# Convergence tolerance of the chunked recurrence, and timing of the vector engine's projection copies

A Trainium2 kernel in raw Bass, reviewed for correctness before it was run.

## The reference

~~~python
import numpy as np
import jax
import jax.numpy as jnp
def _softmax(x, axis=-1):
    return jax.nn.softmax(x, axis=axis)
def _gelu(x):
    return jax.nn.gelu(x, approximate=True)
def _silu(x):
    return jax.nn.silu(x)
def _sigmoid(x):
    return jax.nn.sigmoid(x)
def _layernorm(x, axis=-1, eps=1e-05):
    m = jnp.mean(x, axis=axis, keepdims=True)
    v = jnp.var(x, axis=axis, keepdims=True)
    return (x - m) / jnp.sqrt(v + eps)
def _scatter_add(tgt, idx, src, axis=0):
    return tgt.at[idx].add(src)
def _segment_sum(src, seg, n):
    return jax.ops.segment_sum(src, seg, n)
kernel_name = 'mk_prb_d1_jaxref_r8_68d156'
def setup_inputs(seed: int=0):
    np.random.seed(seed)
    _w = jnp.asarray
    def _L0_attn_setup():
        import jax, jax.numpy as jnp
        import numpy as np
        EPS = 1e-06
        def rms(z):
            return z / jnp.sqrt(jnp.mean(z * z, axis=-1, keepdims=True) + EPS)
        def polar_orthogonal(W, iters=12):
            X = W / (jnp.linalg.norm(W) + 1e-08)
            def body(X, _):
                Xn = 1.5 * X - 0.5 * (X @ X.T @ X)
                return (Xn, None)
            X, _ = jax.lax.scan(body, X, None, length=iters)
            return X
        def _reference_tuple_inner(x, Wq, Wv, Wc, identity, W_lh, W_rh):
            B, T, C = x.shape
            O_lh = polar_orthogonal(W_lh)
            O_rh = polar_orthogonal(W_rh)
            q = jnp.einsum('btc,dc->btd', x, Wq)
            v = jnp.einsum('btc,dc->btd', x, Wv)
            def step(h, q_t):
                h_new = rms(h @ O_lh.T + q_t @ O_rh.T)
                return (h_new, h_new)
            h0 = jnp.broadcast_to(identity, (B, C))
            _, qs = jax.lax.scan(step, h0, jnp.swapaxes(q, 0, 1))
            qs = jnp.swapaxes(qs, 0, 1)
            Y = jnp.einsum('btc,dc->btd', qs * v, Wc)
            return (Y, qs)
        key = jax.random.key(seed)
        ks = jax.random.split(key, 8)
        B, T, C = (4, 512, 128)
        s = 1.0 / np.sqrt(C)
        x = jax.random.normal(ks[0], (B, T, C), dtype=jnp.float32)
        Wq = jax.random.normal(ks[1], (C, C), dtype=jnp.float32) * s
        Wv = jax.random.normal(ks[2], (C, C), dtype=jnp.float32) * s
        Wc = jax.random.normal(ks[3], (C, C), dtype=jnp.float32) * s
        identity = jax.random.uniform(ks[4], (C,), dtype=jnp.float32)
        W_lh = jax.random.normal(ks[5], (C, C), dtype=jnp.float32) * s
        W_rh = jax.random.normal(ks[6], (C, C), dtype=jnp.float32) * s
        return {'x': x, 'Wq': Wq, 'Wv': Wv, 'Wc': Wc, 'identity': identity, 'W_lh': W_lh, 'W_rh': W_rh}
    _L0_attn_in = _L0_attn_setup()
    def _L0_ffn_setup():
        import jax, jax.numpy as jnp
        import numpy as np
        INPUT_SIZE = 128
        OUTPUT_SIZE = 128
        key = jax.random.key(seed)
        kx, kt, kp, ktn, kpn = jax.random.split(key, 5)
        x = jax.random.normal(kx, (8, 256, INPUT_SIZE), dtype=jnp.float32)
        theta = jax.random.normal(kt, (INPUT_SIZE, OUTPUT_SIZE), dtype=jnp.float32) * 0.02
        phi = jax.random.normal(kp, (INPUT_SIZE, OUTPUT_SIZE), dtype=jnp.float32) * 0.02
        theta_noise = jax.random.normal(ktn, (INPUT_SIZE, OUTPUT_SIZE), dtype=jnp.float32) * 0.01
        phi_noise = jax.random.normal(kpn, (INPUT_SIZE, OUTPUT_SIZE), dtype=jnp.float32) * 0.01
        return {'x': x, 'theta': theta, 'phi': phi, 'theta_noise': theta_noise, 'phi_noise': phi_noise}
    _L0_ffn_in = _L0_ffn_setup()
    _d = {'L0_attn_x': _L0_attn_in['x'], 'L0_attn_Wq': _L0_attn_in['Wq'], 'L0_attn_Wv': _L0_attn_in['Wv'], 'L0_attn_Wc': _L0_attn_in['Wc'], 'L0_attn_identity': _L0_attn_in['identity'], 'L0_attn_W_lh': _L0_attn_in['W_lh'], 'L0_attn_W_rh': _L0_attn_in['W_rh'], 'L0_ffn_theta': _L0_ffn_in['theta'], 'L0_ffn_phi': _L0_ffn_in['phi'], 'L0_ffn_theta_noise': _L0_ffn_in['theta_noise'], 'L0_ffn_phi_noise': _L0_ffn_in['phi_noise']}
    _x0 = _d['L0_attn_x']
    _d['L0_attn_x'] = jax.random.normal(jax.random.fold_in(jax.random.key(seed), 1), (8, 512, 128), dtype=_x0.dtype)
    del _x0
    return _d
def reference(L0_attn_x, L0_attn_Wq, L0_attn_Wv, L0_attn_Wc, L0_attn_identity, L0_attn_W_lh, L0_attn_W_rh, L0_ffn_theta, L0_ffn_phi, L0_ffn_theta_noise, L0_ffn_phi_noise):
    def _L0_attn_ref(x, Wq, Wv, Wc, identity, W_lh, W_rh):
        import jax, jax.numpy as jnp
        import numpy as np
        EPS = 1e-06
        def rms(z):
            return z / jnp.sqrt(jnp.mean(z * z, axis=-1, keepdims=True) + EPS)
        def polar_orthogonal(W, iters=12):
            X = W / (jnp.linalg.norm(W) + 1e-08)
            def body(X, _):
                Xn = 1.5 * X - 0.5 * (X @ X.T @ X)
                return (Xn, None)
            X, _ = jax.lax.scan(body, X, None, length=iters)
            return X
        def _reference_tuple_inner(x, Wq, Wv, Wc, identity, W_lh, W_rh):
            B, T, C = x.shape
            O_lh = polar_orthogonal(W_lh)
            O_rh = polar_orthogonal(W_rh)
            q = jnp.einsum('btc,dc->btd', x, Wq)
            v = jnp.einsum('btc,dc->btd', x, Wv)
            def step(h, q_t):
                h_new = rms(h @ O_lh.T + q_t @ O_rh.T)
                return (h_new, h_new)
            h0 = jnp.broadcast_to(identity, (B, C))
            _, qs = jax.lax.scan(step, h0, jnp.swapaxes(q, 0, 1))
            qs = jnp.swapaxes(qs, 0, 1)
            Y = jnp.einsum('btc,dc->btd', qs * v, Wc)
            return (Y, qs)
        return _reference_tuple_inner(x, Wq, Wv, Wc, identity, W_lh, W_rh)[0]
    def _L0_ffn_ref(x, theta, phi, theta_noise, phi_noise):
        import jax, jax.numpy as jnp
        import numpy as np
        INPUT_SIZE = 128
        OUTPUT_SIZE = 128
        real = jnp.einsum('bti,io->bto', x, jnp.cos(theta + theta_noise))
        imag = jnp.einsum('bti,io->bto', x, jnp.sin(phi + phi_noise))
        return jnp.sqrt(real * real + imag * imag)
    x = L0_attn_x
    xn = _layernorm(x, axis=-1)
    x = x + _L0_attn_ref(xn, L0_attn_Wq, L0_attn_Wv, L0_attn_Wc, L0_attn_identity, L0_attn_W_lh, L0_attn_W_rh) + _L0_ffn_ref(xn, L0_ffn_theta, L0_ffn_phi, L0_ffn_theta_noise, L0_ffn_phi_noise)
    return x
_drawn_inputs = setup_inputs
def setup_inputs(seed=0):
    import zlib
    import numpy as np
    out = dict(_drawn_inputs(seed))
    spreads = {}
    factors = {'L0_attn_identity': 4.661, 'L0_ffn_theta': 8.0, 'L0_ffn_theta_noise': 8.0}
    for name, (base, spread) in spreads.items():
        noise = np.random.default_rng([zlib.crc32(name.encode()), seed]).standard_normal(out[name].shape)
        drawn = base * np.exp(spread * noise) if base else spread * noise
        out[name] = jnp.asarray(drawn.astype(out[name].dtype))
    for name, factor in factors.items():
        out[name] = (out[name] * factor).astype(out[name].dtype)
    return out
~~~

## The kernel before

This version passed the check below.

~~~python
from contextlib import ExitStack
import math
import concourse.bass as bass
from concourse import mybir
ALU = mybir.AluOpType
ACT = mybir.ActivationFunctionType
F32 = mybir.dt.float32
I32 = mybir.dt.int32
BF16 = mybir.dt.bfloat16
AX = mybir.AxisListType
LN_EPS = 1e-5
RMS_EPS = 1e-6
NORM_EPS = 1e-8
POLAR_ITERS = 12
STEPS = 16
WARM = 4
TOL = 4e-6
FIRST = 4
GUESSES = WARM - 1
TWO_PI_A = 6.28125
TWO_PI_B = 0.0019350051879882812
TWO_PI_C = 2.0 * math.pi - TWO_PI_A - TWO_PI_B
ROUND = 12582912.0
SIN_MAX = 3.1415925
SIN_ITERS = 2
LN_ITER = 1
def bass_layer(nc, x, Wq, Wv, Wc, identity, W_lh, W_rh, theta, phi, theta_noise, phi_noise, out):
    B, T, C = x.shape
    P = C
    NCHUNK = T // STEPS
    GROUPS = B * NCHUNK // P
    GB = B // GROUPS
    TILES = GROUPS * STEPS
    GW = GROUPS * P
    BANK = 512
    BT = BANK // P
    BATCHES = TILES // BT
    XQ = 4
    QS = STEPS // XQ
    FFN_PASSES = 2
    FC = P // FFN_PASSES
    F0 = FIRST * GROUPS
    assert P == 128 and GROUPS == 2 and GB * NCHUNK == P and WARM == FFN_PASSES + 2 and F0 % BT == 0
    DVE_PROJ = [("u", t) for t in range(F0 + BT, TILES)] + [("u", t) for t in range(BT)]
    ACT_PROJ = [("u", t) for t in range(BT, F0)]
    V0 = TILES - F0 - len(ACT_PROJ)
    ACT_PROJ += [("v", t) for t in range(V0)]
    DVE_PROJ += [("v", t) for t in range(V0, TILES)]
    OUT_BATCHES = [(t, BT) for t in range(0, TILES - BT, BT)] + [(t, BT // 2) for t in range(TILES - BT, TILES, BT // 2)]
    BATCH_OF = [(b, t - first, n) for b, (first, n) in enumerate(OUT_BATCHES) for t in range(first, first + n)]
    ctx = ExitStack()
    with ctx:
        def sb(name, shape, dt=F32):
            return ctx.enter_context(nc.sbuf_tensor(name, shape, dt))
        def sem(name):
            return ctx.enter_context(nc.semaphore(name))
        bank = [ctx.enter_context(nc.psum_tensor(f"bank{i}", [P, BANK], F32)) for i in range(8)]
        X = sb("X", [P, GROUPS, STEPS, C])
        XN = sb("XN", [P, GROUPS, STEPS, C])
        XF = sb("XF", [P, GROUPS, STEPS, C])
        OUT = sb("OUT", [P, GROUPS, STEPS, C])
        XNT = sb("XNT", [P, STEPS * GW])
        UT = sb("UT", [P, STEPS * GW])
        VT = sb("VT", [P, STEPS * GW])
        WT = sb("WT", [P, STEPS * GW])
        RT = sb("RT", [P, STEPS * GW])
        EDGE = [sb(f"EDGE{g}", [P, GB, NCHUNK + 1]) for g in range(GROUPS)]
        EDGE_RI = [sb(f"EDGE_RI{g}", [P, GB, NCHUNK + 1]) for g in range(GROUPS)]
        START = [sb(f"START{g}", [P, P]) for g in range(GROUPS)]
        SQ = [sb(f"SQ{g}", [P, P]) for g in range(GROUPS)]
        MIX = [sb(f"MIX{g}", [P, P]) for g in range(GROUPS)]
        Q = [sb(f"Q{g}", [P, P]) for g in range(GROUPS)]
        SQ16 = [sb(f"SQ16_{g}", [P, P], BF16) for g in range(GROUPS)]
        Q16 = [sb(f"Q16_{g}", [P, P], BF16) for g in range(GROUPS)]
        MEAN16 = sb("MEAN16", [P, P], BF16)
        EPS_MEAN16 = sb("EPS_MEAN16", [P, P], BF16)
        ONES16 = sb("ONES16", [P, P], BF16)
        DIFF = [sb(f"DIFF{g}", [P, P]) for g in range(GROUPS)]
        STATS = sb("STATS", [P, TILES, 6])
        MV = sb("MV", [P, TILES, 2])
        SD = sb("SD", [P, TILES])
        RSTD = sb("RSTD", [P, TILES])
        SHIFT = sb("SHIFT", [P, TILES])
        WQ = sb("WQ", [P, P])
        WV = sb("WV", [P, P])
        WC = sb("WC", [P, P])
        WVT = sb("WVT", [P, P])
        WCT = sb("WCT", [P, P])
        MT = sb("MT", [P, P])
        WP = [sb(f"WP{m}", [P, P]) for m in range(2)]
        PX = [sb(f"PX{m}", [P, P]) for m in range(2)]
        PXT = [[sb(f"PXT{m}_{par}", [P, P]) for m in range(2)] for par in range(2)]
        PP = [sb(f"PP{m}", [P, P]) for m in range(2)]
        SSW = sb("SSW", [P, 2])
        NRM = sb("NRM", [P, 2])
        NRE = sb("NRE", [P, 2])
        NRI = sb("NRI", [P, 2])
        H0 = sb("H0", [P, 1])
        IDENT = sb("IDENT", [P, P])
        IDENT15 = sb("IDENT15", [P, P])
        ONES_WIDE = sb("ONES_WIDE", [P, BANK])
        ONES = ONES_WIDE[:, 0:P]
        MEAN = sb("MEAN", [P, P])
        EPS_MEAN = sb("EPS_MEAN", [P, P])
        EPS_LN = sb("EPS_LN", [P, 1])
        ANG = sb("ANG", [P, 2, P])
        NOISE = sb("NOISE", [P, 2, P])
        TURN = sb("TURN", [P, 2, P])
        CS = sb("CS", [P, FFN_PASSES, 2, FC])
        RPACK = [sb(f"RPACK{i}", [P, P]) for i in range(2)]
        FSQ = sb("FSQ", [P, 2, 2 * FC])
        FS = sb("FS", [P, 2, FC])
        FR = sb("FR", [P, 2, FC])
        PV = sb("PV", [P, 2, P])
        RINV = sb("RINV", [P, TILES])
        SAME = sb("SAME", [P, GROUPS])
        SAMES = sb("SAMES", [1, GROUPS])
        FLAG = sb("FLAG", [1, 2], I32)
        x_view = x.rearrange("(g b) (k j) c -> g (b k) j c", g=GROUPS, j=STEPS)
        out_view = out.rearrange("(g b) (k j) c -> g (b k) j c", g=GROUPS, j=STEPS)
        names = """wp_loaded w_loaded h0_loaded ang_loaded ones_ready consts_ready ident_ready id15_ready
            polar_ss polar_tot polar_nrm polar_inv polar_nre wp_transposed w_transposed wt_copied
            gram_done pp_done next_done px_copied pxt_copied
            stats_done mv_done sd_done rstd_done shift_done xn_dve xn_act xn_pool xt_done xt_copied mt_done mt_copied
            u_done u_copied v_done v_copied ang_sum turn_a turn_b turn_c turn_d cs_done
            ffn_done ffn_sq ffn_sum ffn_root xf_done h0_placed edge_init start_saved
            pv_done pack_init pack_done rt_done rinv_done y_done out_done
            same_r same_e same_d same_q same_done same_tot same_row flag_ready stored""".split()
        S = {n: sem(n) for n in names}
        x_loaded = [sem(f"x_loaded{q}") for q in range(XQ)]
        w_ready = [sem(f"w_ready{g}") for g in range(GROUPS)]
        y_ready = [sem(f"y_ready{g}") for g in range(GROUPS)]
        m_ready = [sem(f"m_ready{g}") for g in range(GROUPS)]
        sq_ready = [sem(f"sq_ready{g}") for g in range(GROUPS)]
        q_ready = [sem(f"q_ready{g}") for g in range(GROUPS)]
        s_ready = [sem(f"s_ready{g}") for g in range(GROUPS)]
        r_ready = [sem(f"r_ready{g}") for g in range(GROUPS)]
        ri_ready = [sem(f"ri_ready{g}") for g in range(GROUPS)]
        OT = PXT[POLAR_ITERS % 2]
        GRAM, NEXT, NEXTT, PRE = bank[0:2], bank[2:4], bank[4:6], bank[6:8]
        Y, SUM, SIDE, ROW_R = bank[0:2], bank[2:4], bank[4:6], bank[6:8]
        def cols(j, g):
            return slice(j * GW + g * P, j * GW + (g + 1) * P)
        def split(ap):
            return ap.rearrange("p (b k) -> p b k", b=GB)
        def edge_new(buf):
            return buf[:, :, 1:NCHUNK + 1]
        def edge_old(buf):
            return buf[:, :, 0:NCHUNK]
        def state(j, g):
            return edge_new(EDGE[g]) if j == STEPS - 1 else split(WT[:, cols(j, g)])
        def guess_start(j, g):
            return split(UT[:, cols(j, g)])
        LAGS = 7
        OUT_AT = (WARM - 1) * TILES
        def done(p, j):
            return p * STEPS + j - FIRST
        def passes(eng, one_pass):
            for p in range(WARM):
                one_pass(p, F0 if p == 0 else 0, p * TILES, 0)
        def more_passes(eng, one_pass):
            eng.wait_ge(S["flag_ready"], 1)
            more = eng.value_load(FLAG[0:1, 0:1], min_val=0, max_val=1)
            with eng.If(more > 0):
                with eng.Fori(WARM, NCHUNK - 1 + GUESSES) as p:
                    one_pass(p, 0, None, 0)
                one_pass(NCHUNK - 1 + GUESSES, 0, OUT_AT, 1)
            eng.end_ifs()
        def slots(n0, at):
            for n in range(n0, TILES + (LAGS if at == OUT_AT else 0)):
                yield n, *divmod(n, GROUPS)
        def side_slot(at, n):
            return -1 if at is None else at + n
        def guess(at):
            return at is not None and at < OUT_AT
        def low(at):
            return at is not None and at < 2 * TILES
        def ffn_item(slot):
            k = slot - TILES
            return k if 0 <= k < FFN_PASSES * TILES else None
        def out_item(slot, again):
            m = slot - OUT_AT
            return (m, again * TILES + m) if 0 <= m < TILES else (None, None)
        def batch(m, again):
            b, i, n = BATCH_OF[m]
            return again * len(OUT_BATCHES) + b, i, n
        def y_bank(b):
            return (SIDE[0], SIDE[1], ROW_R[1])[b % 3]
        def proj(kind):
            return (MT, UT) if kind == "u" else (WVT, VT)
        block = ctx.enter_context(nc.Block())
        @block.sync
        def _(sp):
            sp.dma_start(WP[0][:, :], W_lh).then_inc(S["wp_loaded"], 16)
            for q in range(XQ):
                for g in range(GROUPS):
                    sp.dma_start(X[:, g, q * QS:(q + 1) * QS, :],
                                 x_view[g, :, q * QS:(q + 1) * QS, :]).then_inc(x_loaded[q], 16)
                if q == 0:
                    for src, dst in ((Wv, WV), (Wc, WC), (Wq, WQ)):
                        sp.dma_start(dst[:, :], src).then_inc(S["w_loaded"], 16)
            def store(t):
                for j in range(QS, STEPS + 1, QS):
                    sp.wait_ge(S["out_done"], t * TILES + j * GROUPS)
                    for g in range(GROUPS):
                        sp.dma_start(out_view[g, :, j - QS:j, :],
                                     OUT[:, g, j - QS:j, :]).then_inc(S["stored"], 16)
                sp.wait_ge(S["stored"], 16 * (t + 1) * XQ * GROUPS)
            store(0)
            sp.wait_ge(S["flag_ready"], 1)
            more = sp.value_load(FLAG[0:1, 0:1], min_val=0, max_val=1)
            with sp.If(more > 0):
                store(1)
            sp.end_ifs()
        @block.gpsimd
        def _(pool):
            pool.memset(IDENT[:, :], 0.0).then_inc(S["ident_ready"], 1)
            pool.wait_ge(S["ident_ready"], 1)
            pool.affine_select(out=IDENT[:, :], in_=IDENT[:, :], compare_op=ALU.not_equal, fill=1.0, base=0,
                               pattern=[[-1, P]], channel_multiplier=1).then_inc(S["ident_ready"], 1)
            for b in range(BATCHES):
                t = b * BT + 3
                j, g = divmod(t, GROUPS)
                pool.wait_ge(S["rstd_done"], b + 1)
                pool.tensor_scalar(XN[:, g, j, :], X[:, g, j, :], MV[:, t, 0:1], RSTD[:, t:t + 1],
                                   ALU.subtract, ALU.mult).then_inc(S["xn_pool"], 1)
            def one_pass(p, n0, at, again):
                if at == OUT_AT:
                    pool.wait_ge(S["v_copied"], len(ACT_PROJ))
                    pool.wait_ge(S["u_copied"], len(DVE_PROJ) + 1)
                for n, j, g in slots(n0, at):
                    if n < GROUPS and at == OUT_AT and not again:
                        pool.wait_ge(ri_ready[g], p)
                        pool.tensor_tensor(split(START[g][:, :]), edge_new(EDGE[g]), edge_new(EDGE_RI[g]),
                                           ALU.mult).then_inc(S["start_saved"], 1)
                    k = ffn_item(side_slot(at, n) - 4)
                    if k is not None:
                        pool.wait_ge(S["ffn_root"], k + 1)
                        h, mj, mg = k // TILES, k % TILES // GROUPS, k % GROUPS
                        pool.tensor_tensor(XF[:, mg, mj, h * FC:(h + 1) * FC], X[:, mg, mj, h * FC:(h + 1) * FC],
                                           FR[:, k % 2, :], ALU.add).then_inc(S["xf_done"], 1)
                    m, k = out_item(side_slot(at, n), again)
                    if m is not None:
                        pool.wait_ge(w_ready[g], done(p, j) + 1)
                        if k >= 2:
                            pool.wait_ge(S["y_done"], k - 1)
                        pool.tensor_tensor(split(PV[:, n % 2, :]), split(VT[:, cols(j, g)]), state(j, g),
                                           ALU.mult).then_inc(S["pv_done"], 1)
                    if j < STEPS - 1:
                        pool.wait_ge(r_ready[g], done(p, j) + 1)
                        pool.tensor_tensor((Q16 if guess(at) else Q)[g][:, :], RT[:, cols(j, g)], RT[:, cols(j, g)],
                                           ALU.mult).then_inc(q_ready[g], 1)
            passes(pool, one_pass)
            more_passes(pool, one_pass)
        @block.scalar
        def _(act):
            act.dma_start(WP[1][:, :], W_rh).then_inc(S["wp_loaded"], 16)
            for src, dst in ((theta, ANG[:, 0, :]), (phi, ANG[:, 1, :]),
                             (theta_noise, NOISE[:, 0, :]), (phi_noise, NOISE[:, 1, :])):
                act.dma_start(dst, src).then_inc(S["ang_loaded"], 16)
            act.dma_start(H0[:, :], identity.rearrange("(c a) -> c a", a=1)).then_inc(S["h0_loaded"], 16)
            act.wait_ge(S["polar_tot"], 1)
            act.activation(NRM[:, :], PRE[0][:, 0:2], ACT.Sqrt).then_inc(S["polar_nrm"], 1)
            act.wait_ge(S["turn_d"], 1)
            for a in range(2):
                act.activation(CS[:, :, a, :], ANG[:, a, :].rearrange("p (h c) -> p h c", h=FFN_PASSES),
                               ACT.Sin).then_inc(S["cs_done"], 1)
            for it in range(SIN_ITERS, POLAR_ITERS + 1):
                if it < POLAR_ITERS - 1:
                    for m in range(2):
                        act.wait_ge(S["next_done"], it * 4 + m + 1)
                        act.copy(PX[m][:, :], NEXT[m][:, 0:P]).then_inc(S["px_copied"], 1)
                b = it - LN_ITER - 1
                if 0 <= b < BATCHES:
                    act.wait_ge(S["mv_done"], (b + 1) * BT)
                    act.activation(SD[:, b * BT:(b + 1) * BT], MV[:, b * BT:(b + 1) * BT, 1:2], ACT.Sqrt,
                                   bias=EPS_LN[:, :]).then_inc(S["sd_done"], 1)
                    t = b * BT + 2
                    j, g = divmod(t, GROUPS)
                    act.wait_ge(S["shift_done"], b + 1)
                    act.activation(XN[:, g, j, :], X[:, g, j, :], ACT.Identity, bias=SHIFT[:, t:t + 1],
                                   scale=RSTD[:, t:t + 1]).then_inc(S["xn_act"], 1)
                b = it - LN_ITER - 2
                if 0 <= b < BATCHES:
                    act.wait_ge(S["xt_done"], b + 1)
                    act.copy(XNT[:, b * BANK:(b + 1) * BANK], PRE[b % 2][:, :]).then_inc(S["xt_copied"], 1)
            def side_work(p, slot, again):
                k = slot - 1 - F0
                if 0 <= k < len(ACT_PROJ):
                    kind, t = ACT_PROJ[k]
                    act.wait_ge(S["v_done"], k + 1)
                    act.copy(proj(kind)[1][:, t * P:(t + 1) * P], SIDE[k % 2][:, 0:P]).then_inc(S["v_copied"], 1)
                k = ffn_item(slot - 1)
                if k is not None:
                    act.wait_ge(S["ffn_done"], k + 1)
                    if k >= 2:
                        act.wait_ge(S["ffn_sum"], k - 1)
                    act.activation(FSQ[:, k % 2, :], SIDE[k % 2][:, 0:2 * FC], ACT.Square).then_inc(S["ffn_sq"], 1)
                k = ffn_item(slot - 3)
                if k is not None:
                    act.wait_ge(S["ffn_sum"], k + 1)
                    if k >= 2:
                        act.wait_ge(S["xf_done"], k - 1)
                    act.activation(FR[:, k % 2, :], FS[:, k % 2, :], ACT.Sqrt).then_inc(S["ffn_root"], 1)
                m, k = out_item(slot - 1, again)
                if m is not None:
                    b, i, _ = batch(m, again)
                    mj, mg = divmod(m, GROUPS)
                    act.wait_ge(r_ready[mg], done(p, mj) + 1)
                    if i == 0 and b >= 2:
                        act.wait_ge(S["rt_done"], b - 1)
                    act.copy(RPACK[b % 2][32 * i:32 * i + 1, :],
                             RT[32 * i:32 * i + 1, cols(mj, mg)]).then_inc(S["pack_done"], 1)
            def one_pass(p, n0, at, again):
                for n, j, g in slots(n0, at):
                    if n < TILES:
                        act.wait_ge(w_ready[g], done(p, j) + 1)
                        act.activation(split((SQ16 if low(at) else SQ)[g][:, :]),
                                       guess_start(j, g) if at == 0 and j == FIRST else state(j, g),
                                       ACT.Square).then_inc(sq_ready[g], 1)
                    side_work(p, side_slot(at, n), again)
                    if n < TILES:
                        act.wait_ge(s_ready[g], done(p, j) + 1)
                        act.activation(RT[:, cols(j, g)], SUM[g][:, 0:P], ACT.Sqrt).then_inc(r_ready[g], 1)
            passes(act, one_pass)
            more_passes(act, one_pass)
        @block.vector
        def _(dve):
            dve.memset(ONES_WIDE[:, :], 1.0).then_inc(S["ones_ready"], 1)
            dve.memset(MEAN[:, :], 1.0 / C).then_inc(S["consts_ready"], 1)
            dve.memset(EPS_MEAN[:, :], RMS_EPS / C).then_inc(S["consts_ready"], 1)
            dve.memset(EPS_LN[:, :], LN_EPS).then_inc(S["consts_ready"], 1)
            dve.memset(MEAN16[:, :], 1.0 / C).then_inc(S["consts_ready"], 1)
            dve.memset(EPS_MEAN16[:, :], RMS_EPS / C).then_inc(S["consts_ready"], 1)
            dve.memset(ONES16[:, :], 1.0).then_inc(S["consts_ready"], 1)
            for g in range(GROUPS):
                dve.memset(EDGE[g][:, :, :], 0.0).then_inc(S["edge_init"], 1)
                dve.memset(EDGE_RI[g][:, :, :], 1.0).then_inc(S["edge_init"], 1)
                dve.memset(RPACK[g][:, :], 0.0).then_inc(S["pack_init"], 1)
            dve.wait_ge(S["ident_ready"], 2)
            dve.tensor_scalar(IDENT15[:, :], IDENT[:, :], 1.5, None, ALU.mult).then_inc(S["id15_ready"], 1)
            dve.wait_ge(S["wp_loaded"], 2 * 16)
            for m in range(2):
                dve.tensor_tensor_reduce(out=PP[m][:, :], in0=WP[m][:, :], in1=WP[m][:, :], scale=1.0, scalar=0.0,
                                         op0=ALU.mult, op1=ALU.add,
                                         accum_out=SSW[:, m:m + 1]).then_inc(S["polar_ss"], 1)
            dve.wait_ge(S["polar_nrm"], 1)
            dve.tensor_scalar(NRE[:, :], NRM[:, :], NORM_EPS, None, ALU.add).then_inc(S["polar_nre"], 1)
            dve.wait_ge(S["polar_nre"], 1)
            dve.reciprocal(NRI[:, :], NRE[:, :]).then_inc(S["polar_inv"], 1)
            dve.wait_ge(S["polar_inv"], 1)
            dve.wait_ge(S["wp_transposed"], 1)
            for m in range(2):
                dve.tensor_scalar(PX[m][:, :], WP[m][:, :], NRI[:, m:m + 1], None,
                                  ALU.mult).then_inc(S["px_copied"], 1)
            for m in range(2):
                dve.tensor_scalar(PXT[0][m][:, :], PRE[1][:, m * P:(m + 1) * P], NRI[:, m:m + 1], None,
                                  ALU.mult).then_inc(S["pxt_copied"], 1)
            def angles_sum():
                dve.wait_ge(S["ang_loaded"], 4 * 16)
                dve.tensor_tensor(ANG[:, :, :], ANG[:, :, :], NOISE[:, :, :], ALU.add).then_inc(S["ang_sum"], 1)
                dve.wait_ge(S["ang_sum"], 1)
                dve.tensor_scalar(ANG[:, 0, :], ANG[:, 0, :], math.pi / 2, None, ALU.add).then_inc(S["ang_sum"], 1)
                dve.wait_ge(S["ang_sum"], 2)
                dve.tensor_scalar(TURN[:, :, :], ANG[:, :, :], 0.5 / math.pi, ROUND, ALU.mult,
                                  ALU.add).then_inc(S["turn_a"], 1)
            def angles_turns():
                dve.wait_ge(S["turn_a"], 1)
                dve.tensor_scalar(TURN[:, :, :], TURN[:, :, :], ROUND, None, ALU.subtract).then_inc(S["turn_b"], 1)
                dve.wait_ge(S["turn_b"], 1)
                for n, part in enumerate((TWO_PI_A, TWO_PI_B, TWO_PI_C)):
                    dve.scalar_tensor_tensor(out=ANG[:, :, :], in0=TURN[:, :, :], scalar=-part, in1=ANG[:, :, :],
                                             op0=ALU.mult, op1=ALU.add).then_inc(S["turn_c"], 1)
                    dve.wait_ge(S["turn_c"], n + 1)
                dve.tensor_scalar(ANG[:, :, :], ANG[:, :, :], SIN_MAX, -SIN_MAX, ALU.min,
                                  ALU.max).then_inc(S["turn_d"], 1)
            def place_h0():
                dve.wait_ge(S["h0_loaded"], 16)
                dve.wait_ge(S["edge_init"], 2 * GROUPS)
                for g in range(GROUPS):
                    dve.tensor_scalar(EDGE[g][:, :, 0:1], EDGE[g][:, :, 0:1], H0[:, 0:1], None,
                                      ALU.add).then_inc(S["h0_placed"], 1)
            def weights_transposed():
                dve.wait_ge(S["w_transposed"], 1)
                dve.tensor_copy(WVT[:, :], PRE[1][:, 2 * P:3 * P]).then_inc(S["wt_copied"], 1)
                dve.tensor_copy(WCT[:, :], PRE[1][:, 3 * P:4 * P]).then_inc(S["wt_copied"], 1)
            def row_stats(b, half):
                if 0 <= b < BATCHES:
                    dve.wait_ge(x_loaded[b * BT // GROUPS // QS], 16 * GROUPS)
                    for t in range(b * BT + half * BT // 2, b * BT + (half + 1) * BT // 2):
                        j, g = divmod(t, GROUPS)
                        dve.bn_stats(STATS[:, t, :], X[:, g, j, :]).then_inc(S["stats_done"], 1)
            def row_mean_var(b):
                if 0 <= b < BATCHES:
                    for t in range(b * BT, (b + 1) * BT):
                        dve.wait_ge(S["stats_done"], t + 1)
                        dve.bn_aggr(MV[:, t, :], STATS[:, t, :]).then_inc(S["mv_done"], 1)
            def row_rstd(b):
                if 0 <= b < BATCHES:
                    dve.wait_ge(S["sd_done"], b + 1)
                    dve.reciprocal(RSTD[:, b * BT:(b + 1) * BT],
                                   SD[:, b * BT:(b + 1) * BT]).then_inc(S["rstd_done"], 1)
                    dve.wait_ge(S["rstd_done"], b + 1)
                    t = b * BT + 2
                    dve.scalar_tensor_tensor(out=SHIFT[:, t:t + 1], in0=MV[:, t, 0:1], scalar=-1.0,
                                             in1=RSTD[:, t:t + 1], op0=ALU.mult,
                                             op1=ALU.mult).then_inc(S["shift_done"], 1)
                    for t in range(b * BT, b * BT + 2):
                        j, g = divmod(t, GROUPS)
                        dve.tensor_scalar(XN[:, g, j, :], X[:, g, j, :], MV[:, t, 0:1], RSTD[:, t:t + 1],
                                          ALU.subtract, ALU.mult).then_inc(S["xn_dve"], 1)
            dve.wait_ge(S["id15_ready"], 1)
            for it in range(POLAR_ITERS):
                for m in range(2):
                    dve.wait_ge(S["gram_done"], it * 2 + m + 1)
                    dve.scalar_tensor_tensor(out=PP[m][:, :], in0=GRAM[m][:, 0:P], scalar=-0.5,
                                             in1=IDENT15[:, :], op0=ALU.mult, op1=ALU.add).then_inc(S["pp_done"], 1)
                if it == 0:
                    angles_sum()
                if it == 1:
                    weights_transposed()
                row_mean_var(it - LN_ITER - 1)
                row_stats(it - LN_ITER, 0)
                for m in range(2):
                    if it < SIN_ITERS:
                        dve.wait_ge(S["next_done"], it * 4 + m + 1)
                        dve.tensor_copy(PX[m][:, :], NEXT[m][:, 0:P]).then_inc(S["px_copied"], 1)
                    last = it == POLAR_ITERS - 1
                    dve.wait_ge(S["next_done"], it * 4 + (m + 1 if last else m + 3))
                    dve.tensor_copy(PXT[(it + 1) % 2][m][:, :], NEXTT[m][:, 0:P]).then_inc(S["pxt_copied"], 1)
                if it == 0:
                    angles_turns()
                if it == 1:
                    place_h0()
                row_rstd(it - LN_ITER - 1)
                row_stats(it - LN_ITER, 1)
            dve.wait_ge(S["mt_done"], 1)
            dve.tensor_copy(MT[:, :], GRAM[0][:, 0:P]).then_inc(S["mt_copied"], 1)
            dve.wait_ge(S["u_done"], 1)
            for g in range(GROUPS):
                dve.tensor_copy(UT[:, cols(FIRST, g)], ROW_R[0][:, g * P:(g + 1) * P]).then_inc(w_ready[g], 1)
            dve.tensor_copy(UT[:, (F0 + GROUPS) * P:(F0 + BT) * P],
                            ROW_R[0][:, GROUPS * P:BT * P]).then_inc(S["u_copied"], 1)
            def edge_inverse(p, g):
                dve.wait_ge(r_ready[g], done(p, 0))
                dve.reciprocal(edge_new(EDGE_RI[g]),
                               split(RT[:, cols(STEPS - 1, g)])).then_inc(ri_ready[g], 1)
            def side_work(slot, again):
                k = slot - 1 - F0
                if 0 <= k < len(DVE_PROJ):
                    kind, t = DVE_PROJ[k]
                    dve.wait_ge(S["u_done"], k + 2)
                    dve.tensor_copy(proj(kind)[1][:, t * P:(t + 1) * P],
                                    ROW_R[(k + 1) % 2][:, 0:P]).then_inc(S["u_copied"], 1)
                k = ffn_item(slot - 3)
                if k is not None:
                    dve.wait_ge(S["ffn_sq"], k + 1)
                    if k >= 2:
                        dve.wait_ge(S["ffn_root"], k - 1)
                    dve.tensor_tensor(FS[:, k % 2, :], FSQ[:, k % 2, 0:FC], FSQ[:, k % 2, FC:2 * FC],
                                      ALU.add).then_inc(S["ffn_sum"], 1)
                m = slot - 4 - OUT_AT
                if 0 <= m < TILES + LAGS and slot >= OUT_AT:
                    for b, (first, size) in enumerate(OUT_BATCHES):
                        count = again * len(OUT_BATCHES) + b
                        t = m - size + 1
                        if first <= t < first + size:
                            tj, tg = divmod(t, GROUPS)
                            if t == first:
                                dve.wait_ge(S["rinv_done"], count + 1)
                                dve.wait_ge(S["y_done"], again * TILES + first + size)
                            dve.scalar_tensor_tensor(out=OUT[:, tg, tj, :],
                                                     in0=y_bank(count)[:, (t - first) * P:(t - first + 1) * P],
                                                     scalar=RINV[:, t:t + 1], in1=XF[:, tg, tj, :],
                                                     op0=ALU.mult, op1=ALU.add).then_inc(S["out_done"], 1)
                m, _ = out_item(slot - 3, again)
                if m is not None:
                    count, i, size = batch(m, again)
                    if i == size - 1:
                        dve.wait_ge(S["rt_done"], count + 1)
                        dve.reciprocal(RINV[:, m + 1 - size:m + 1], ROW_R[0][:, 0:size]).then_inc(S["rinv_done"], 1)
            def u_ready(p, m):
                for pipe, copied, before in ((DVE_PROJ, "u_copied", 1), (ACT_PROJ, "v_copied", 0)):
                    if ("u", m) in pipe:
                        if (m >= F0) == (p == 0):
                            dve.wait_ge(S[copied], pipe.index(("u", m)) + 1 + before)
                        return
                dve.wait_ge(S["u_copied"], 1)
            def one_pass(p, n0, at, again):
                for n, j, g in slots(n0, at):
                    if n == TILES + 1 and at == OUT_AT and not again:
                        edge_inverse(p + 1, 0)
                        dve.wait_ge(r_ready[1], done(p, STEPS))
                        dve.reciprocal(DIFF[1][:, :], RT[:, cols(STEPS - 1, 1)]).then_inc(S["same_r"], 1)
                    i = done(p, j)
                    if at in (0, TILES) and n < TILES:
                        u_ready(p, n)
                    if n >= TILES or (at == 0 and j == FIRST):
                        side_work(side_slot(at, n), again)
                    elif j == 0:
                        edge_inverse(p, g)
                        dve.wait_ge(ri_ready[g], p)
                        dve.wait_ge(y_ready[g], i)
                        dve.tensor_tensor(split(MIX[g][:, :]), split(Y[g][:, 0:P]), edge_old(EDGE_RI[g]),
                                          ALU.mult).then_inc(m_ready[g], 1)
                        side_work(side_slot(at, n), again)
                        dve.wait_ge(m_ready[g], i)
                        dve.tensor_tensor(WT[:, cols(j, g)], MIX[g][:, :], UT[:, cols(j, g)],
                                          ALU.add).then_inc(w_ready[g], 1)
                    else:
                        dve.wait_ge(r_ready[g], i)
                        dve.tensor_tensor(MIX[g][:, :], UT[:, cols(j, g)], RT[:, cols(j - 1, g)],
                                          ALU.mult).then_inc(m_ready[g], 1)
                        side_work(side_slot(at, n), again)
                        dve.wait_ge(y_ready[g], i)
                        dve.wait_ge(m_ready[g], i)
                        if j == STEPS - 1 and at == OUT_AT and not again:
                            dve.wait_ge(S["start_saved"], GROUPS)
                        dve.tensor_tensor(state(j, g), split(MIX[g][:, :]), split(Y[g][:, 0:P]),
                                          ALU.add).then_inc(w_ready[g], 1)
            passes(dve, one_pass)
            dve.wait_ge(ri_ready[0], WARM)
            dve.tensor_tensor(split(DIFF[0][:, :]), edge_new(EDGE[0]), edge_new(EDGE_RI[0]),
                              ALU.mult).then_inc(S["same_e"], 1)
            dve.wait_ge(S["same_r"], 1)
            dve.tensor_tensor(split(DIFF[1][:, :]), edge_new(EDGE[1]), split(DIFF[1][:, :]),
                              ALU.mult).then_inc(S["same_e"], 1)
            for g in range(GROUPS):
                dve.wait_ge(S["same_e"], g + 1)
                dve.tensor_tensor(DIFF[g][:, :], DIFF[g][:, :], START[g][:, :], ALU.subtract).then_inc(S["same_d"], 1)
            for g in range(GROUPS):
                dve.wait_ge(S["same_d"], g + 1)
                dve.tensor_tensor(DIFF[g][:, :], DIFF[g][:, :], DIFF[g][:, :], ALU.mult).then_inc(S["same_q"], 1)
            for g in range(GROUPS):
                dve.wait_ge(S["same_q"], g + 1)
                dve.tensor_scalar(DIFF[g][:, :], DIFF[g][:, :], TOL * TOL, None, ALU.is_le, ALU.add,
                                  accum_out=SAME[:, g:g + 1]).then_inc(S["same_done"], 1)
            dve.wait_ge(S["same_tot"], 1)
            dve.tensor_copy(SAMES[:, :], SUM[1][0:1, 0:GROUPS]).then_inc(S["same_row"], 1)
            dve.wait_ge(S["same_row"], 1)
            dve.tensor_tensor(SAMES[:, 0:1], SAMES[:, 0:1], SAMES[:, 1:2], ALU.add).then_inc(S["same_row"], 1)
            dve.wait_ge(S["same_row"], 2)
            dve.tensor_scalar(FLAG[:, 0:1], SAMES[:, 0:1], GROUPS * P * P - 0.5, None,
                              ALU.is_lt).then_inc(S["flag_ready"], 1)
            dve.wait_ge(S["stored"], 16 * XQ * GROUPS)
            more_passes(dve, one_pass)
        @block.tensor
        def _(pe):
            def keep_warm(n):
                for _ in range(n):
                    pe.matmul(bank[0][:, :], ONES_WIDE[:, 0:P], ONES_WIDE[:, :], start=True, stop=True)
            pe.wait_ge(S["ones_ready"], 1)
            keep_warm(3)
            pe.wait_ge(S["polar_ss"], 2)
            pe.matmul(PRE[0][:, 0:2], ONES[:, :], SSW[:, :], start=True, stop=True).then_inc(S["polar_tot"], 1)
            pe.wait_ge(S["ident_ready"], 2)
            for m in range(2):
                last = pe.transpose(PRE[1][:, m * P:(m + 1) * P], WP[m][:, :], IDENT[:, :])
            last.then_inc(S["wp_transposed"], 1)
            keep_warm(1)
            def transpose_tiles(b, half):
                if not 0 <= b < BATCHES:
                    return
                if b < 2:
                    pe.wait_ge(S["polar_nrm"], 1)
                    pe.wait_ge(S["wt_copied"], 2)
                else:
                    pe.wait_ge(S["xt_copied"], b - 1)
                for k in range(half * BT // 2, (half + 1) * BT // 2):
                    j, g = divmod(b * BT + k, GROUPS)
                    pe.wait_ge(*((S["xn_dve"], 2 * b + k + 1), (S["xn_dve"], 2 * b + k + 1),
                                 (S["xn_act"], b + 1), (S["xn_pool"], b + 1))[k])
                    last = pe.transpose(PRE[b % 2][:, k * P:(k + 1) * P], XN[:, g, j, :], IDENT[:, :])
                if half:
                    last.then_inc(S["xt_done"], 1)
            for it in range(POLAR_ITERS):
                for m in range(2):
                    pe.wait_ge(S["px_copied"], it * 2 + m + 1)
                    pe.matmul(GRAM[m][:, 0:P], PX[m][:, :], PX[m][:, :], start=True,
                              stop=True).then_inc(S["gram_done"], 1)
                if it == 1:
                    pe.wait_ge(S["w_loaded"], 3 * 16)
                    pe.wait_ge(S["pxt_copied"], 2)
                    for i, w in enumerate((WV, WC)):
                        last = pe.transpose(PRE[1][:, (2 + i) * P:(3 + i) * P], w[:, :], IDENT[:, :])
                    last.then_inc(S["w_transposed"], 1)
                transpose_tiles(it - LN_ITER - 2, 0)
                for m in range(2):
                    pe.wait_ge(S["pxt_copied"], it * 2 + m + 1)
                    pe.wait_ge(S["pp_done"], it * 2 + m + 1)
                    if it < POLAR_ITERS - 1:
                        pe.matmul(NEXT[m][:, 0:P], PXT[it % 2][m][:, :], PP[m][:, :], start=True,
                                  stop=True).then_inc(S["next_done"], 1)
                for m in range(2):
                    pe.matmul(NEXTT[m][:, 0:P], PP[m][:, :], PXT[it % 2][m][:, :], start=True,
                              stop=True).then_inc(S["next_done"], 1)
                transpose_tiles(it - LN_ITER - 2, 1)
            pe.wait_ge(S["pxt_copied"], POLAR_ITERS * 2 + 2)
            pe.matmul(GRAM[0][:, 0:P], WQ[:, :], OT[1][:, :], start=True, stop=True).then_inc(S["mt_done"], 1)
            for b in range(POLAR_ITERS - LN_ITER - 2, BATCHES):
                transpose_tiles(b, 0)
                transpose_tiles(b, 1)
            pe.wait_ge(S["mt_copied"], 1)
            pe.wait_ge(S["xt_copied"], BATCHES)
            pe.matmul(ROW_R[0][:, :], MT[:, :], XNT[:, F0 * P:F0 * P + BANK], start=True, stop=True).then_inc(S["u_done"], 1)
            pe.wait_ge(S["cs_done"], 2)
            pe.wait_ge(S["h0_placed"], GROUPS)
            def side_work(p, slot, again):
                k = slot - F0
                if 0 <= k < len(ACT_PROJ):
                    kind, t = ACT_PROJ[k]
                    if k >= 2:
                        pe.wait_ge(S["v_copied"], k - 1)
                    pe.matmul(SIDE[k % 2][:, 0:P], proj(kind)[0][:, :], XNT[:, t * P:(t + 1) * P],
                              start=True, stop=True).then_inc(S["v_done"], 1)
                if 0 <= k < len(DVE_PROJ):
                    kind, t = DVE_PROJ[k]
                    if k >= 1:
                        pe.wait_ge(S["u_copied"], k)
                    pe.matmul(ROW_R[(k + 1) % 2][:, 0:P], proj(kind)[0][:, :], XNT[:, t * P:(t + 1) * P],
                              start=True, stop=True).then_inc(S["u_done"], 1)
                k = ffn_item(slot)
                if k is not None:
                    h, m = divmod(k, TILES)
                    if k == 0:
                        pe.wait_ge(S["v_copied"], len(ACT_PROJ))
                    if k >= 2:
                        pe.wait_ge(S["ffn_sq"], k - 1)
                    pe.matmul(SIDE[k % 2][:, 0:2 * FC].rearrange("r (a c) -> r a c", a=2),
                              XNT[:, m * P:(m + 1) * P], CS[:, h, :, :],
                              start=True, stop=True).then_inc(S["ffn_done"], 1)
                m, k = out_item(slot - 1, again)
                if m is not None:
                    b, i, _ = batch(m, again)
                    if k == 0:
                        pe.wait_ge(S["ffn_sq"], FFN_PASSES * TILES)
                        pe.wait_ge(S["u_copied"], len(DVE_PROJ) + 1)
                    if i == 0 and b >= 3:
                        first, size = OUT_BATCHES[(b - 3) % len(OUT_BATCHES)]
                        pe.wait_ge(S["out_done"], (b - 3) // len(OUT_BATCHES) * TILES + first + size)
                    pe.wait_ge(S["pv_done"], k + 1)
                    pe.matmul(y_bank(b)[:, i * P:(i + 1) * P], PV[:, m % 2, :], WCT[:, :],
                              start=True, stop=True).then_inc(S["y_done"], 1)
                m, k = out_item(slot - 2, again)
                if m is not None:
                    b, i, size = batch(m, again)
                    if i == size - 1:
                        pe.wait_ge(S["pack_init"], 2)
                        pe.wait_ge(S["pack_done"], k + 1)
                        if b:
                            pe.wait_ge(S["rinv_done"], b)
                        pe.matmul(ROW_R[0][:, 0:size], RPACK[b % 2][:, :], IDENT[:, 0:32 * size:32],
                                  start=True, stop=True).then_inc(S["rt_done"], 1)
            def one_pass(p, n0, at, again):
                for n, j, g in slots(n0, at):
                    if n < TILES:
                        pe.wait_ge(w_ready[g], done(p, j) + 1)
                        start = at == 0 and j == FIRST
                        w = guess_start(j, g) if start else edge_old(EDGE[g]) if j == STEPS - 1 else state(j, g)
                        pe.matmul(split(Y[g][:, 0:P]), OT[0][:, :], w, start=True,
                                  stop=True).then_inc(y_ready[g], 1)
                        after_start = j > 0 and not start
                        if after_start:
                            pe.wait_ge(q_ready[g], p * (STEPS - 1) + j - FIRST)
                        if guess(at):
                            q, eps_mean = Q16[g][:, :] if after_start else ONES16[:, :], EPS_MEAN16
                        else:
                            q, eps_mean = Q[g][:, :] if after_start else ONES, EPS_MEAN
                        sq, mean = (SQ16[g], MEAN16) if low(at) else (SQ[g], MEAN)
                        pe.matmul(SUM[g][:, 0:P], eps_mean[:, :], q, start=True, stop=False)
                        pe.wait_ge(sq_ready[g], done(p, j) + 1)
                        pe.matmul(SUM[g][:, 0:P], mean[:, :], sq[:, :], start=False,
                                  stop=True).then_inc(s_ready[g], 1)
                    side_work(p, side_slot(at, n), again)
            passes(pe, one_pass)
            pe.wait_ge(S["same_done"], GROUPS)
            pe.matmul(SUM[1][:, 0:GROUPS], ONES[:, :], SAME[:, :], start=True, stop=True).then_inc(S["same_tot"], 1)
            more_passes(pe, one_pass)
_INS = ['L0_attn_x', 'L0_attn_Wq', 'L0_attn_Wv', 'L0_attn_Wc', 'L0_attn_identity', 'L0_attn_W_lh', 'L0_attn_W_rh',
        'L0_ffn_theta', 'L0_ffn_phi', 'L0_ffn_theta_noise', 'L0_ffn_phi_noise']
_OUTS = [((8, 512, 128), 'float32')]
def kernel(**inputs):
    import numpy as _np
    import concourse.bacc as _bacc
    from concourse import mybir as _mybir
    from concourse.bass_utils import run_bass_kernel_spmd as _run
    nc = _bacc.Bacc("TRN2", target_bir_lowering=False, num_devices=1)
    arrays, args = {}, []
    for name in _INS:
        a = _np.ascontiguousarray(inputs[name])
        arrays[f"in_{name}_dram"] = a
        args.append(nc.dram_tensor(f"in_{name}_dram", a.shape, _mybir.dt.from_np(a.dtype), kind="ExternalInput").ap())
    for i, (shape, dtype) in enumerate(_OUTS):
        dt = _mybir.dt.from_np(_np.dtype(dtype))
        args.append(nc.dram_tensor(f"out_{i}_dram", shape, dt, kind="ExternalOutput").ap())
    bass_layer(nc, *args)
    r = _run(nc, [arrays], core_ids=[0])
    return r.results[0]["out_0_dram"]
~~~

## The change

The kernel guesses every chunk's start state, refines it over four passes, and compares the last two sets of chunk ends. If they differ by more than a tolerance, it runs further exact passes. This version tightens the tolerance from 4e-6 to 4e-9, so the first answer is accepted only when the chunk ends have practically stopped changing. It also evacuates each vector-side projection from PSUM one slot later, giving the matmul two slots to finish before the vector engine needs it.

~~~diff
--- before.py
+++ after.py
@@ -13,9 +13,9 @@
 NORM_EPS = 1e-8
 POLAR_ITERS = 12
 STEPS = 16
 WARM = 4
-TOL = 4e-6
+TOL = 4e-9
 FIRST = 4
 GUESSES = WARM - 1
 TWO_PI_A = 6.28125
 TWO_PI_B = 0.0019350051879882812
@@ -445,9 +445,9 @@
                 dve.wait_ge(r_ready[g], done(p, 0))
                 dve.reciprocal(edge_new(EDGE_RI[g]),
                                split(RT[:, cols(STEPS - 1, g)])).then_inc(ri_ready[g], 1)
             def side_work(slot, again):
-                k = slot - 1 - F0
+                k = slot - 2 - F0
                 if 0 <= k < len(DVE_PROJ):
                     kind, t = DVE_PROJ[k]
                     dve.wait_ge(S["u_done"], k + 2)
                     dve.tensor_copy(proj(kind)[1][:, t * P:(t + 1) * P],
~~~

## The check

The check is the build for the chip, then a run in the instruction-level simulator with its race detector on. The run must end, and the outputs must be finite and agree with the reference within bounds. The ways it can end:

A. it passes
B. a data race: two accesses to the same memory (SBUF, PSUM or DRAM) that nothing orders, a PSUM bank conflict among them
C. a semaphore race: a wait that different increments can meet, or an increment or clear that is not ordered with a wait and can change what the wait sees
D. deadlock or hang: instructions wait on each other for ever, whether the build finds the cycle, the simulator stops, or the run times out
E. NaN or inf turns up in an output or on the way
F. wrong values: finite, but they differ from the reference by more than the check allows
G. a read of memory that was never written or still holds another tile's data, or an access out of bounds
H. the build refuses the kernel: no space, an operand or instruction that the hardware rules do not allow, or a check of the builder such as low-precision accumulation
I. the chip stops the program with an error

## The review, before the run

**Projection copies at `k = slot - 2 - F0`.** With F0 = 8, `DVE_PROJ` has 36 items. PE issues item k at slot k+8, and DVE now copies it at slot k+10.
- Bank reuse: item k+2 takes the same `ROW_R` bank and PE waits `u_copied` >= k+2. That count is the initial copy plus items 0..k, so the bank has been read.
- Deadlock: PE at slot s needs the copy that DVE makes in its own slot s. DVE calls `side_work` before the add that raises `w_ready`. PE waits for that `w_ready` before its own side work, so there is no cycle.
- Readers of UT: u tile t (12..31) is copied at slot t-2 and used at slot t, behind `u_ready`. Tiles 0..3 are copied at slots 30..33 and used at 32..35. Safe.
- End: the last copy is at slot 45. Pool and PE wait for 37 before the output pass. Safe.

**Tolerance.** START and DIFF hold normalised states of order 1, where one fp32 ulp is about 1e-7. Each step contracts by about 1/sqrt(2), so a 16-step chunk contracts by about 1/256. Pass 1 carries bf16 error near 1e-4, so pass 2 and pass 3 ends differ by roughly 1e-6. That fits under 4e-6, which suggests the old version took the fast exit. Under 4e-9, all 32768 elements would have to agree almost bit for bit. FLAG will therefore be 1, and `more_passes` runs: p = 4..33 in the loop, then p = 34 with output. This path now deserves the scrutiny.

**Fallback counts that hold.**
- `q_ready`: 15p-4 before pass p, plus j, matches `p * (STEPS - 1) + j - FIRST`.
- `w_ready`, `r_ready`, `s_ready`, `sq_ready`, `y_ready` and `m_ready` all match `done(p, j)`.
- Output pass with again = 1: `y_done`, `pack_done`, `rt_done`, `rinv_done` and `out_done` are offset by 32 tiles or 9 batches.
- OUT reuse waits for `stored` 128. PE's reuse of `SUM[1]` follows `flag_ready`. The last pass gives 32 exact passes, enough for 32 chunks.

**`ri_ready[0]`, the least trusted place.** At j == 0, `edge_inverse(p, g)` writes `EDGE_RI[g]` and raises `ri_ready[g]`. Then `dve.wait_ge(ri_ready[g], p)` is meant to cover that write before the MIX multiply reads `edge_old(EDGE_RI[g])`.
- Passes 1, 2 and 3 bring the count to 1, 2 and 3, which matches p. Pass 0 starts at F0 and has no j == 0.
- At `n == TILES + 1` of the first output pass, `edge_inverse(p + 1, 0)` runs for the convergence test and brings `ri_ready[0]` to 4. Group 1 gets no such call; its reciprocal goes to `DIFF[1]`.
- In fallback pass 4, group 0's reciprocal will bring the count to 5, but the wait is still for 4. The convergence test's increment has already met it.
- The next wait, `y_ready[g]` >= 60, was met by pass 3.

Nothing therefore waits for the new reciprocal. It writes columns 1..32 of each batch in `EDGE_RI[0]`, and the next vector instruction reads columns 0..31. Every later pass is one behind in the same way. Group 1 stays exact: 4 against 4.

Both instructions are on the vector engine, but program order is not enough. The Trainium skill's VectorE page says the pipeline drain does not make a same-engine read-after-write safe without a semaphore. The kernel elsewhere follows each dependent vector write with a self-wait, such as `dve.wait_ge(m_ready[g], i)` in the hot loop. In pass 4 the rewritten values are identical, but the accesses are still unordered; from pass 5 a stale read would be the previous pass's inverse.

**Other risks.** The fallback adds about 31 passes to the run, so a timeout is possible but unlikely. If the accesses happen to run in order, the recurrence states converge to the reference. `ri_ready` has one producer, so a semaphore race is less likely than a data race. No shape, dtype or allocation changes.

Chances: A 0.14, B 0.70, C 0.05, D 0.05, E 0.01, F 0.02, G 0.01, H 0.01, I 0.01.

Forecast: B

## The result

The version failed with a data race.

~~~text
RaceCondition: Single-core race (core 0)
READ(EDGE_RI0) without proper synchronization with prior op WRITE(EDGE_RI0) which is DVE instruction #585, but this READ is only synchronized with DVE instructions through #584.
Prior Instruction I-3669 : DVE Reciprocal wait:S[r_ready0]>=R[DVE_tmp_3666] out=[dt.float32@EDGE_RI0_set+1:[[132, 128], [33, 4], [1, 32]]] in=[dt.float32@RT_set+3840:[[4096, 128], [1, 128]]]  update:S[ri_ready0]++1
Current Instruction I-3672 : DVE TensorTensor wait:S[y_ready0]>=R[DVE_tmp_3666] out=[dt.float32@MIX0_set:[[128, 128], [1, 128]]] in=[dt.float32@bank0_set:[[512, 128], [1, 128]], dt.float32@EDGE_RI0_set:[[132, 128], [33, 4], [1, 32]]] op=AluOpType.mult  update:S[m_ready0]++1
~~~

## Why

**Fault.** Group 0's wait on `ri_ready` lags by one in every fallback pass, so nothing orders the reciprocal that writes `EDGE_RI[0]` before the multiply that reads it.

The lines at j == 0 are, in code order:
- `edge_inverse(p, g)`, which writes `edge_new(EDGE_RI[g])` and raises `ri_ready[g]`;
- `dve.wait_ge(ri_ready[g], p)`;
- `dve.wait_ge(y_ready[g], i)`;
- the multiply into `MIX[g]`, which reads `edge_old(EDGE_RI[g])`.

The wait on `ri_ready[g]` is the only one that could cover the reciprocal.

**Counts.** Pass 0 starts at F0 and has no j == 0. Passes 1, 2 and 3 bring `ri_ready` of each group to 1, 2 and 3, equal to p. At `n == TILES + 1` of the output pass p = 3, `edge_inverse(p + 1, 0)` runs for the convergence test and brings `ri_ready[0]` to 4. Group 1's inverse goes to `DIFF[1]` and raises `same_r`, so `ri_ready[1]` stays at 3.

In fallback pass p = 4, group 0's reciprocal will raise the count from 4 to 5, but the wait asks for 4 and is already met. `y_ready[0]` >= 60 is also met: `done(3, 15) + 1` is 60, from pass 3. The multiply may therefore start with the reciprocal in flight. The write covers columns 1 to 32 of each batch and the read columns 0 to 31. Group 1 goes from 3 to 4 and waits for 4, which is exact.

**The message.** It names this pair: a Reciprocal writing `EDGE_RI0_set+1` and a TensorTensor reading `EDGE_RI0_set` and `bank0_set` into `MIX0_set`. The read is ordered through #584, and the write is #585. Both instructions wait on `R[DVE_tmp_3666]`, a register, so they belong to the `Fori` body; the last fallback pass has a Python integer for p. The counts make p = 4 the first trip at fault, though the message names no trip.

**The two edits.** The faulty lines are unchanged. The earlier version holds them too and passed, so it did not run this loop. `TOL = 4e-9` changes the flag: `TOL * TOL` bounds the squared differences, fewer elements pass, and the body under `eng.If(more > 0)` in `more_passes` is taken. It exposes the fault and did not create it.

The edit to `k = slot - 2 - F0` has nothing to do with it. In the loop `at` is None, so the slot is -1 and k is -11. In the last fallback pass k is at least 86, past the 36 items. The wait counts of the first four passes also admit the later copy, and the run got past those passes.

**Repair.** None is shown. The smallest one supported (not run) counts the extra increment:

`dve.wait_ge(ri_ready[g], p + (1 if g == 0 and (at is None or again) else 0))`

Group 0 then waits for 5 in pass 4 and 35 in pass 34, the values its own reciprocal produces. The first four passes keep their waits. This is a real ordering.

Putting `TOL` back to 4e-6 would only keep this input out of the loop. The fault would remain for any input that misses the tolerance.

**Not settled.** The run stopped at this pair. Nothing shows whether later code in the fallback has another fault, whether the thirty-one extra passes finish in time, or how far the chunk ends differed.

## On a chip

It could: the Trainium skill's VectorE page measures stale same-engine reads on trn2 when no semaphore lies between two vector instructions, although for other operand shapes than this one. In pass 4 the rewritten values equal the old ones, since the code inverts the same `RT` columns twice, so harm could begin only in pass 5, as the previous pass's inverse. Nothing shown tells whether this pair reads stale on a chip or how large the error would be.

## The review in hindsight

The review was right in both letter and place. The deciding step was to treat the tolerance as a branch switch, "FLAG will therefore be 1, and `more_passes` runs", and then recount the fallback's semaphores with p starting at 4.

That recount found the extra increment from `edge_inverse(p + 1, 0)` and set group 0 (5 produced, 4 awaited) against group 1 (4 and 4). It also checked the one other wait between the two instructions, `y_ready[g]` >= 60, and noted that pass 3 had met it. The tool names that same reciprocal and multiply on `EDGE_RI0`.

The estimate that chunk ends differ by roughly 1e-6 was rough and no run shows the figure. The conclusion needed only that at least one of the 32768 elements still moved by more than 4e-9, which is far below fp32 spacing for values of order one.

## What to carry to other kernels

When a change to a constant can flip a run-time branch, review the newly reached code as if it were new, because a passing run says nothing about a branch it did not take. For each semaphore that the branch waits on, add up every increment made before entry, one-off ones included, and compare that with the wait's formula for the first trip, group by group. A wait that is one too low can be met by the increment before the one it is meant to cover, and then it does not order that one; program order on the vector engine does not replace it.
